# A change to a kernel

A Trainium2 kernel in raw Bass. Each change is traced through the code before it is run; then its result is given, and at the end why.

## The inputs

The reference program's inputs, by name, type and shape:

~~~text
x: float32 [2500, 512]
src: int32 [40000]
dst: int32 [40000]
L0_gnn_W: float32 [512, 512]
L0_gnn_b_w: float32 [512]
L0_gnn_a: float32 [1024]
L0_gnn_b_a: float32 []
L0_ffn_Wg: float32 [512, 8]
L0_ffn_bg: float32 [8]
L0_ffn_W1: float32 [8, 512, 256]
L0_ffn_b1: float32 [8, 256]
L0_ffn_W2: float32 [8, 256, 512]
L0_ffn_b2: float32 [8, 512]
~~~

## The kernel

This version passes the check below. Parts that the changes do not touch are left out, as marked.

~~~python
from contextlib import ExitStack
import concourse.bass as bass
from concourse import mybir
P = 128
F32 = mybir.dt.float32
F32R = mybir.dt.float32r
BF16 = mybir.dt.bfloat16
I32 = mybir.dt.int32
I16 = mybir.dt.int16
ALU = mybir.AluOpType
ACT = mybir.ActivationFunctionType
AX = mybir.AxisListType
EPS = 1e-5
SLOPE = 0.2
FINITE = 3.0e38
def gnn_moe_kernel(nc, x, src, dst, gnn_W, gnn_b_w, gnn_a, gnn_b_a, Wg, bg, W1, b1, W2, b2, out):
    N, D = x.shape
    E = src.shape[0]
    KT = D // P
    NT = -(-N // P)
    LAST = N - (NT - 1) * P
    NTN = NT * P
    CH = -(-E // P)
    CJ = -(-CH // P)
    GC = 2
    RING = 16
    U = 4
    NG = -(-CH // GC)
    GC_LAST = CH - GC * (NG - 1)
    NGR = -(-NG // RING) * RING
    SR = U
    BACK = 2
    HD = D // 2
    HALF = HD + 1
    ROW = 2 * HALF + 2
    ONE, S_SRC = HD, 2 * HALF - 1
    NX, F = W1.shape[0], W1.shape[2]
    HF = F // P
    ITEMS = 2 * NT
    TILES = (2 * N + NX * (P - 1)) // P
    ROUNDS = -(-TILES // 4)
    ROUNDS_MIN = -(-(-(-2 * N // P)) // 4)
    YR = 4
    LAG = YR + 2
    table = nc.dram_tensor("node_table", [NTN, ROW], F32).ap()
    xn_table = nc.dram_tensor("xn_table", [NTN, D], F32).ap()
    result = nc.dram_tensor("result", [NTN + YR * P, D], F32).ap()
    with ExitStack() as ctx:
        def sb(name, shape, dt):
            return ctx.enter_context(nc.sbuf_tensor(name, shape, dt))
        def sem(name):
            return ctx.enter_context(nc.semaphore(name))
# ... lines 53 to 63 left out
        def size(shape, dt):
            n = 1
            for k in shape[1:]:
                n *= k
            return -(-n * (2 if dt in (BF16, I16) else 4) // 32) * 32
        def sg(name, shape, dt, into=None):
            top[0] += size(shape, dt)
            return (into or ctx).enter_context(nc.sbuf_tensor(name, shape, dt))
        def reach(name, end, into=None):
            if end > top[0]:
                sg(name, [P, (end - top[0]) // 4], F32, into)
            assert top[0] <= end
# ... lines 76 to 79 left out
        layer = ctx.enter_context(ExitStack())
        sg("two_slots", [P, 2 * GC, ROW], F32, layer)
        xT = sg("xT", [P, 2, 2, KT, 2 * P], F32R, layer)
        Wb = sg("Wb", [P, 2, KT, D], F32R, layer)
# ... lines 84 to 86 left out
        top[0] = ring
        rows = sg("rows", [P, RING, GC, ROW], F32, first)
        assert layer_end <= top[0]
        before = top[0]
        E1 = sg("E1", [P, 3, GC, P], F32, first)
        E2x = sg("E2x", [P, 3, GC, P], F32, first)
        Wt = sg("Wt", [P, 3, GC, P], F32, first)
        S = sg("S", [P, SR + 1, GC, P], F32, first)
        reach("edges_end", before + 14 * 4 * P * 4, first)
        after = top[0]
        sdst_b = sg("sdst_b", [P, NTN], F32, first)
        lane = sg("lane", [P, SR + 1, GC], F32, first)
        node_id = sg("node_id", [P, NTN], I16, first)
        ba_b = sg("ba_b", [P, 1], F32, first)
        srcT = sg("srcT", [P, NG * GC], I32, first)
        dstT = sg("dstT", [P, NG * GC], F32, first)
        ch_mm = sg("ch_mm", [P, 2, CJ], F32, first)
        window = sg("window", [1, NGR + BACK], I32, first)
# ... lines 105 to 153 left out
        need = sg("need", [1, 4 * ROUNDS], I32)
        gi = sg("gi", [P, YR, 1], I32)
        si = sg("si", [P, YR, 1], I32)
        b1_b = sg("b1_b", [P, NX, F], F32)
        layer = ctx.enter_context(ExitStack())
        second = top[0]
        xn2 = sg("xn2", [P, 2, 2, D], F32, layer)
        xnT = sg("xnT", [P, 2, KT, 2, P], F32, layer)
        layer.close()
        top[0] = second
        b2_b = sg("b2_b", [P, NX, D], F32)
        logT = sg("logT", [NX, 2, 2 * P], F32)
        Wg_sb = sg("Wg_sb", [P, KT, NX], F32)
        bg_c = sg("bg_c", [NX, 1], F32)
        count_i = sg("count_i", [P, P], I32)
        count = sg("count", [P, P], F32)
        count_b = sg("count_b", [P, P], BF16)
        part_i = sg("part_i", [P, 1], I32)
        order_i = sg("order_i", [P, NX], I32)
        order = sg("order", [P, NX], F32)
        order_v = sg("order_v", [P, NT, NX], F32)
        first_i = sg("first_i", [P, 2, NT], I32)
        first_b = sg("first_b", [P, ITEMS], BF16)
        part1 = sg("part1", [P, 1], F32)
        beyond = sg("beyond", [P, 4 * ROUNDS], F32)
        beyond_i = sg("beyond_i", [P, 4 * ROUNDS], I32)
        valid = sg("valid", [P, 2, NT], F32)
        below = sg("below", [P, P], F32)
        all_1 = sg("all_1", [P, P], F32)
        prob = sg("prob", [P, 2, NT], F32)
        score = sg("score", [P, NT, NX], F32)
        pr = sg("pr", [P, NT, NX], F32)
        pick = sg("pick", [P, NT, NX], F32)
        red = sg("red", [P, NT], F32)
        choice = sg("choice", [P, NX, 2, NT], F32)
        rank = sg("rank", [P, NX, ITEMS], F32)
        zeros = sg("zeros", [P, NX * ITEMS], F32)
        per = sg("per", [P, 7, NX], F32)
        per_i = sg("per_i", [P, NX], I32)
        pos = sg("pos", [P, ITEMS], F32)
        pos_i = sg("pos_i", [P, 3, ITEMS], I32)
        pos_f = sg("pos_f", [P, 2, ITEMS], F32)
        prob_b = sg("prob_b", [P, 3, ITEMS], BF16)
        prob_r = sg("prob_r", [P, 2, ITEMS], F32)
        inv = sg("inv", [P, 3, TILES], F32)
        ends = sg("ends", [1, TILES, NX], F32)
        end_n = sg("end_n", [1, TILES], F32)
        begun = sg("begun", [1, 4 * ROUNDS, NX], F32)
        first_tile = sg("first_tile", [1, 4 * ROUNDS], F32)
        turn = sg("turn", [1, YR], I32)
        adds_i = sg("adds_i", [1, 4 * ROUNDS, YR], I32)
        adds_f = sg("adds_f", [1, 4 * ROUNDS, YR], F32)
        place_i = sg("place_i", [1, YR], I32)
        pair = [ctx.enter_context(nc.psum_tensor(f"ps{i}", [P, 2, 512], F32)) for i in range(4)]
        ps = [pair[i // 2][:, i % 2, :] for i in range(8)]
        psT = [[ps[2 * s], ps[2 * s + 1]] for s in range(2)]
        ps_h = [[ps[4], ps[5]], [ps[6], ps[7]]]
        ps_edge = ps_h[1]
        ps_d = [ps[3], ps[2], ps[4], ps[5], ps[7]]
        assert 4 * len(ps_d) - 4 <= NT - 2 and NT <= 4 * len(ps_d)
        ps_agg = pair[0:3]
        ps_E2, ps_id = ps[6][:, 0:GC * P].rearrange("p (c n) -> p c n", c=GC), ps[7][:, 0:P]
        ps_logT = [ps[6], ps[7]]
        ps_logit, ps_sum, ps_inv, ps_share = ps[4], ps[5], ps[6], ps[7]
        ps_lo = [ps[2], ps[3]]
        ps_x, ps_hT, ps_hid, ps_y = ps[0], ps[1], [ps[2], ps[3]], [ps[4], ps[5]]
        def halves(ap):
            return ap.rearrange("p (a d) -> p a d", a=2)
        def x_of(t):
            return x_all[:, bass.ds(t, 1), :].rearrange("p t d -> p (t d)")
        def features(t):
            return acc[:, bass.ds(t, 1), :, 0:HD].rearrange("p t a d -> p (t a) d")
        ld_x = [[sem(f"ld_x{s}{j}") for j in range(2)] for s in range(2)]
        ld_W, ld_edge, ld_par = sem("ld_W"), sem("ld_edge"), sem("ld_par")
        x_pad, pads, ident_ok, ids_ok, zeros_ok = sem("x_pad"), sem("pads"), sem("ident_ok"), sem("ids_ok"), sem("zeros_ok")
        dv = sem("dv_setup")
        W_hi, W_ok, cst_ok, edges_f, edges_ps, edges_ok = (sem(n) for n in (
            "W_hi", "W_ok", "cst_ok", "edges_f", "edges_ps", "edges_ok"))
        mm_ps, win_ok, mm_ok = sem("mm_ps"), sem("win_ok"), sem("mm_ok")
        stats_ok, std_ok, rstd_ok, xn_ok = (sem(n) for n in ("stats_ok", "std_ok", "rstd_ok", "xn_ok"))
        xT_ps, xT_hi, xT_lo = sem("xT_ps"), sem("xT_hi"), sem("xT_lo")
        h_ps, row_ok, d_ps, d_ok = (sem(n) for n in ("h_ps", "row_ok", "d_ps", "d_ok"))
        dot_ok, s_ok, s_dst_ok = sem("dot_ok"), sem("s_ok"), sem("s_dst_ok")
        st_row = [[sem(f"st_row{s}{j}") for j in range(2)] for s in range(2)]
        got = [sem(f"got{r}") for r in range(RING)]
        exp_ok, id_ok = sem("exp_ok"), sem("id_ok")
        max_ok = [sem("max_ok0"), sem("max_ok1")]
        S_ok, agg_ok = sem("S_ok"), sem("agg_ok")
        xexp_ok, xmax_ok, xS_ok, xagg_ok = (sem(n) for n in ("xexp_ok", "xmax_ok", "xS_ok", "xagg_ok"))
        acc_ok, added, xadded = sem("acc_ok"), sem("added"), sem("xadded")
        st_xn = [[sem(f"st_xn_{s}{j}") for j in range(2)] for s in range(2)]
        ld_b = sem("ld_b")
        ld_late, ld_W1 = sem("ld_late"), sem("ld_W1")
        ld_W2 = [sem(f"ld_W2_{e}") for e in range(NX)]
        W2_hi_ok, W2_lo_ps, W2_lo_ok, hidT_lo = sem("W2_hi_ok"), sem("W2_lo_ps"), sem("W2_lo_ok"), sem("hidT_lo")
        minus_ok = sem("minus_ok")
        x1_ok, stats2_ok, aggr2_ok, std2_ok, rstd2_ok, xn2_ok = (sem(n) for n in (
            "x1_ok", "stats2_ok", "aggr2_ok", "std2_ok", "rstd2_ok", "xn2_ok"))
        xnT_ps, xnT_ok, logT_ps, logT_ok, logit_ps = (sem(n) for n in (
            "xnT_ps", "xnT_ok", "logT_ps", "logT_ok", "logit_ps"))
        shift_ok, exp2_ok, cnt_ok, cnt_ps = sem("shift_ok"), sem("exp2_ok"), sem("cnt_ok"), sem("cnt_ps")
        hot_v_ok, hot_ok, hot_p_ok = sem("hot_v_ok"), sem("hot_ok"), sem("hot_p_ok")
        inv_ps, share_ps, src_ok, routed = sem("inv_ps"), sem("share_ps"), sem("src_ok"), sem("routed")
        consts_ok, share_ok = sem("consts_ok"), sem("share_ok")
        st_x1 = sem("st_x1")
        gi_ok, si_ok = sem("gi_ok"), sem("si_ok")
        got_x = [sem(f"got_x{r}") for r in range(YR)]
        put_y = [sem(f"put_y{r}") for r in range(YR)]
        need_ok, add_free = sem("need_ok"), sem("add_free")
        x_ps, x_ok, hid_ps, hid_ok, gelu_ok, hidT_ps, hidT_ok, y_ps, yb_ok, y_ok = (sem(n) for n in (
            "x_ps", "x_ok", "hid_ps", "hid_ok", "gelu_ok", "hidT_ps", "hidT_ok", "y_ps", "yb_ok", "y_ok"))
        st_out = sem("st_out")
        def experts(eng, regs, i):
            eng.load(regs, expert_of[0:1, bass.ds(i, len(regs))])
        def expert_in(eng, reg):
            return nc.s_assert_within(eng.snap(reg), 0, NX - 1,
                                      skip_runtime_bounds_check_because="the table's words are built so")
        def over_steps(eng, step):
            for u in range(4):
                step(u, u % 2)
            with eng.Fori(2, NT // 4 - 1) as i:
                for s in range(2):
                    step(2 * i + s, s)
            for u in range(NT // 2 - 2, NT // 2 + 2):
                step(u, u % 2)
        def over_tiles(eng, regs, step):
            def some(i, n, at):
                if regs:
                    experts(eng, regs[0:n + 1], i)
                for k in range(n):
                    step(at + k, i + k, regs[k + 1] if regs else None, regs[k] if regs else None,
                         (True, at + k >= 1, at + k >= 2))
            some(0, 4, 0)
# ... lines 287 to 292 left out
            for k in range(2):
                step(k, 4 * n_rounds + k, regs[k + 1] if regs else None, regs[k] if regs else None,
                     (False, k == 0, True))
            return n_rounds
        def slot_count(m, r):
            return 16 * (m // YR) + 16 if isinstance(m, int) else 4 * (m - r % YR) + 16
        def rounds_in(eng):
            reg = eng.alloc_register("rounds")
            eng.load([reg], rounds[0:1, 0:1])
            more = nc.s_assert_within(eng.snap(reg) & 7, 0, ROUNDS - ROUNDS_MIN,
                                      skip_runtime_bounds_check_because="so many items there are")
            return eng.snap(more + ROUNDS_MIN)
        def window_words(eng, regs, i, back=0, each=RING):
            eng.load(regs, window[0:1, bass.ds(each * i + BACK - back, len(regs))])
        def field(word, shift, mask, most):
            return nc.s_assert_within((word >> shift) & mask if shift else word & mask, 0, most,
                                      skip_runtime_bounds_check_because="the table's words are built so")
        def tile_in(word):
            return field(word, 0, 31, NT - 1)
        def extra_in(word):
            return field(word, 5, 31, NT - 1)
        def before_in(word):
            return field(word, 10, 4095, NG * NT)
        def tile_of(value):
            return nc.s_assert_within(value, 0, NT - 1, skip_runtime_bounds_check_because="a tile of the window")
        block = ctx.enter_context(nc.Block())
        @block.sync
        def _(sp):
            def load_x(u, s, j):
                if u is not None:
                    tile = x[0:(NT - 1) * P, :].rearrange("(t p) d -> t p d", p=P)[bass.ds(2 * u + j, 1)]
                    sp.dma_start(x_all[:, bass.ds(2 * u + j, 1), :].rearrange("p t d -> p (t d)"),
                                 tile.rearrange("t p d -> (t p) d")).then_inc(ld_x[s][j], 16)
                else:
                    sp.wait_ge(x_pad, 1)
                    sp.dma_start(x_all[0:LAST, NT - 1, :], x[(NT - 1) * P:N, :]).then_inc(ld_x[s][j], 16)
            def store_rows(u, s, i):
                sp.wait_ge(s_ok, u + 1)
                for j in range(2):
                    sp.wait_ge(row_ok, 2 * u + j + 1)
                    sp.dma_start(table[bass.ds((2 * u + j) * P, P), :], rows[:, s, j, :])\
                        .then_inc(st_row[s][j], 16)
# ... lines 335 to 338 left out
            load_x(1, 1, 1)
            full = (CH - 1) * P if E % P else E
            sp.wait_ge(pads, 1)
            for k, e in enumerate((src, dst)):
# ... lines 343 to 353 left out
            def load_ahead(u, s, last=False):
                for j in range(2):
                    sp.wait_ge(xn_ok, 2 * (u - 2) + j + 1)
                    load_x(*((None, s, j) if last and j == 1 else (u, s, j)))
            load_ahead(2, 0)
            with sp.Fori(0, 3) as i:
# ... lines 360 to 370 left out
            def store_xn(u, s):
                for j in range(2):
                    sp.wait_ge(xn2_ok, 2 * u + j + 1)
                    sp.dma_start(xn_table[bass.ds((2 * u + j) * P, P), :], xn2[:, s, j, :]).then_inc(st_xn[s][j], 16)
            def load_W1(e):
                sp.dma_start(W1_e[:, bass.ds(e, 1), :, :].rearrange("p e k f -> p (e k) f"),
                             W1.rearrange("e (k p) f -> p e k f", p=P)[:, bass.ds(e, 1)]
                             .rearrange("p e k f -> p (e k) f")).then_inc(ld_W1, 16)
            def load_W2(e):
                sp.dma_start(W2_e[:, e, :, :], W2[e].rearrange("(k p) d -> p k d", p=P)).then_inc(ld_W2[e], 16)
            def x_step(u, s):
                sp.wait_ge(x1_ok, 2 * u + 2)
                for j in range(2):
                    sp.dma_start(halves(result[bass.ds((2 * u + j) * P, P), :]), features(2 * u + j)).then_inc(st_x1, 16)
                store_xn(u, s)
# ... lines 386 to 412 left out
        def _(pool):
# ... lines 414 to 421 left out
            nc.gpsimd.memset(rows[:, 0:2, :, ROW - 1:ROW], 0.0).then_inc(pads, 1)
            nc.gpsimd.iota(node_id[:, :], pattern=[[1, NTN]], base=0, channel_multiplier=0)
            nc.gpsimd.memset(acc[:, :, :, :], 0.0).then_inc(ids_ok, 1)
            def gather(g):
                if g >= RING - 1:
                    pool.wait_ge(agg_ok, g - RING + 2)
                for c in range(GC if g < NG - 1 else GC_LAST):
                    nc.gpsimd.indirect_dma_start(
                        out=rows[:, g % RING, c, :], out_offset=None, in_=table,
                        in_offset=bass.IndirectOffsetOnAxis(ap=srcT[:, GC * g + c:GC * g + c + 1], axis=0))\
                        .then_inc(got[g % RING], 16)
            pool.wait_ge(edges_ok, 2)
            for s in range(2):
# ... lines 435 to 463 left out
            def copy_gi(i, r):
                nc.gpsimd.tensor_copy(gi[:, r, :], src_row[:, bass.ds(i, 1)]).then_inc(gi_ok, 1)
            def copy_si(i, r):
                nc.gpsimd.tensor_copy(si[:, r, :], dst_row[:, bass.ds(i, 1)]).then_inc(si_ok, 1)
            words = [pool.alloc_register(f"pool_need{k}") for k in range(YR)]
            def needs(i):
                pool.load(words, need[0:1, bass.ds(i, YR)])
            def adds_needed(k):
                word = pool.snap(words[k])
                return [pool.snap((place & 240) + 16) for place in (word << 4, word, word >> 4, word >> 8)]
# ... lines 474 to 476 left out
                def wait_to_add():
                    counts = adds_needed((r - LAG) % YR)
                    pool.wait_ge(y_ok, i - LAG + 1)
                    for k in range(YR):
                        pool.wait_ge(put_y[k], counts[k])
                    pool.sem_inc(add_free, 1)
# ... lines 483 to 534 left out
        def _(pe):
            regs = [pe.alloc_register(f"pe_window{k}") for k in range(RING)]
            pe.wait_ge(ident_ok, 1)
            def edge_columns(k):
                for j in range(CJ):
                    m = pe.transpose(ps_edge[k][:, j * P:(j + 1) * P], edge_f[:, k, j, :], ident[:, :])
                m.then_inc(edges_ps, 1)
            def transposes(u, s):
                for j in range(2):
                    pe.wait_ge(xn_ok, 2 * u + j + 1)
                    for k in range(KT):
                        m = pe.transpose(psT[s][k // 2][:, (k % 2) * 2 * P + j * P:(k % 2) * 2 * P + (j + 1) * P],
                                         xn[:, s, j, k * P:(k + 1) * P], ident[:, :])
                m.then_inc(xT_ps, 1)
# ... lines 549 to 586 left out
            for b in range(len(ps_d)):
                last = b == len(ps_d) - 1
                pe.wait_ge(s_dst_ok, NT // 2 if last else NT // 2 - 1)
                if last:
                    pe.wait_ge(row_ok, NT)
                for t in range(4 * b, min(4 * b + 4, NT)):
                    m = pe.matmul(ps_d[b][:, (t - 4 * b) * P:(t - 4 * b + 1) * P],
                                  s_dst[:, t:t + 1].to_broadcast([P, P]), ident[:, :], start=True, stop=True)
                m.then_inc(d_ps, 1)
            def sums(q, w, r, n=GC):
                for c in range(n):
                    for a in range(2):
                        m = pe.matmul(ps_agg[q][:, a, 0:HALF], S[:, w, c, :], rows[:, r, c, a * HALF:(a + 1) * HALF],
                                      start=(c == 0), stop=(c == n - 1))
                return m
            def group(g, r, i, chunks=GC):
                pe.wait_ge(S_ok, g + 1)
                if not (isinstance(g, int) and g < 2):
                    pe.wait_ge(added, g - 1)
                sums(r % 2, r % SR, r, chunks).then_inc(agg_ok, 1)
                word = pe.snap(regs[r])
                extra = pe.snap(extra_in(word))
                with pe.If(extra > 0):
                    before = pe.snap(before_in(word))
                    with pe.Fori(0, extra) as n:
                        pe.wait_ge(xS_ok, before + n + 2)
                        pe.wait_ge(xadded, before + n + 1)
                        sums(2, SR, r, chunks).then_inc(xagg_ok, 1)
# ... lines 615 to 618 left out
            window_words(pe, regs, 0)
            for r in range(RING):
                group(r, r, 0)
            with pe.Fori(1, NG // RING) as i:
                window_words(pe, regs, i)
                for r in range(RING):
                    group(RING * i + r, r, i)
            window_words(pe, regs, NG // RING)
            for g in range(NG // RING * RING, NG):
                group(g, g % RING, NG // RING, GC if g < NG - 1 else GC_LAST)
            def normal_T(u, s):
                for j in range(2):
                    pe.wait_ge(xn2_ok, 2 * u + j + 1)
                    if j == 0 and not (isinstance(u, int) and u < 2):
                        pe.wait_ge(xnT_ok, u - 1)
                    for k in range(KT):
                        m = pe.transpose(psT[s][j][:, k * P:(k + 1) * P], xn2[:, s, j, k * P:(k + 1) * P], ident[:, :])
                m.then_inc(xnT_ps, 1)
            def logits(u, s):
                pe.wait_ge(xnT_ok, u + 1)
                if not (isinstance(u, int) and u < 2):
                    pe.wait_ge(logT_ok, u - 1)
                for k in range(KT):
                    m = pe.matmul(ps_logT[s][0:NX, 0:2 * P], Wg_sb[:, k, :],
                                  xnT[:, s, k, :, :].rearrange("p j n -> p (j n)"), start=(k == 0), stop=(k == KT - 1))
                m.then_inc(logT_ps, 1)
            def logits_of_nodes(u, s):
                pe.wait_ge(logT_ok, u + 1)
                for j in range(2):
                    m = pe.matmul(ps_logit[:, bass.ds((2 * u + j) * NX, NX)], logT[:, s, j * P:(j + 1) * P],
                                  ident[0:NX, 0:NX], start=True, stop=True)
                m.then_inc(logit_ps, 1)
            def route_step(u, s):
                peeled = isinstance(u, int)
                if not (peeled and u >= NT // 2):
                    normal_T(u, s)
                if not (peeled and (u < 1 or u > NT // 2)):
                    logits(u - 1, 1 - s)
                if not (peeled and u < 2):
                    logits_of_nodes(u - 2, s)
# ... lines 659 to 661 left out
            def W2_low(e):
                pe.wait_ge(W2_hi_ok, e + 1)
                for k in range(HF):
                    if e:
                        pe.wait_ge(W2_lo_ok, HF * (e - 1) + k + 1)
                    pe.matmul(ps_lo[k][:, :], ident[:, :], W2_e[:, e, k, :], start=True, stop=False)
                    pe.matmul(ps_lo[k][:, :], minus_i[:, :], W2_hi[:, e, k, :], start=False, stop=True).then_inc(W2_lo_ps, 1)
# ... lines 669 to 687 left out
            def shares(v):
                pe.wait_ge(hot_p_ok, v + 1)
                for t in range(ITEMS):
                    m = pe.matmul(ps_share[:, 0:TILES], hot_r[:, t, :], hot_p[:, v, t, :],
                                  start=(t == 0 and v == 0), stop=(t == ITEMS - 1 and v == 2))
                if v == 2:
                    m.then_inc(share_ps, 1)
# ... lines 695 to 737 left out
            def tile_count(n, i):
                return 16 * (n // YR + 1) if isinstance(n, int) else 4 * (n - i % YR) + 16
            shares(0)
            pe.wait_ge(routed, 1)
# ... lines 742 to 745 left out
        @block.scalar
        def _(act):
            regs = [act.alloc_register(f"act_window{k}") for k in range(RING)]
            def std_of(u, s):
                act.wait_ge(stats_ok, u + 1)
                nc.scalar.activation(std[:, s, :], mv[:, s, :, 1], ACT.Sqrt, bias=eps[:, :]).then_inc(std_ok, 1)
            def high_xT(u, s):
                act.wait_ge(xT_ps, u + 1)
                if not (isinstance(u, int) and u < 2):
                    act.wait_ge(h_ps, 2 * u - 2)
                for b in range(2):
                    m = nc.scalar.activation(xT[:, s, 0, 2 * b:2 * b + 2, :].rearrange("p k n -> p (k n)"),
                                             psT[s][b][:, :], ACT.Copy)
                m.then_inc(xT_hi, 1)
            def normal(u, s):
                for j in range(2):
                    act.wait_ge(rstd_ok, 4 * u + 4)
                    if not (isinstance(u, int) and u < 2):
                        act.wait_ge(xT_ps, u - 1)
                    nc.scalar.activation(xn[:, s, j, :], x_of(2 * u + j), ACT.Identity, bias=shift[:, s, j:j + 1],
                                         scale=rstd[:, s, j:j + 1]).then_inc(xn_ok, 1)
            std_of(0, 0)
            normal(0, 0)
            act.wait_ge(ld_W, 16)
            nc.scalar.activation(Wb[:, 0, :, :], Wf[:, :, :], ACT.Copy).then_inc(W_hi, 1)
            std_of(1, 1)
            normal(1, 1)
            high_xT(0, 0)
            def scores(u, s, i):
                if not (isinstance(u, int) and u < 2):
                    for j in range(2):
                        act.wait_ge(st_row[s][j], 16 * i)
                act.wait_ge(dot_ok, 4 * u + 4)
                for k, scale in enumerate((1.0, SLOPE)):
                    m = nc.scalar.activation(rows[:, s, 0:2, S_SRC + k:S_SRC + k + 1], s_dot[:, s, 0, :].unsqueeze(2),
                                             ACT.Identity, bias=cst2[:, k:k + 1], scale=scale)
                m.then_inc(s_ok, 1)
                nc.scalar.activation(s_dst[:, bass.ds(2 * u, 2)], s_dot[:, s, 1, :], ACT.Copy).then_inc(s_dst_ok, 1)
            def step(u, s, i, ahead):
                high_xT(u + 1, 1 - s)
                if not (isinstance(u, int) and u < 1):
                    scores(u - 1, 1 - s, i)
                if ahead > 1:
                    std_of(u + 2, s)
                    normal(u + 2, s)
            step(0, 0, 0, 2)
            act.wait_ge(cst_ok, 1)
            step(1, 1, 0, 2)
            step(2, 0, 0, 2)
            with act.Fori(1, NT // 4 - 2) as i:
                step(2 * i + 1, 1, i, 2)
                step(2 * i + 2, 0, i, 2)
            step(NT // 2 - 3, 1, NT // 4 - 2, 2)
            step(NT // 2 - 2, 0, NT // 4 - 2, 1)
            scores(NT // 2 - 2, 0, NT // 4 - 1)
            scores(NT // 2 - 1, 1, NT // 4 - 1)
            for b in range(len(ps_d)):
                act.wait_ge(d_ps, b + 1)
                n = min(4, NT - 4 * b) * P
                nc.scalar.activation(sdst_b[:, 4 * b * P:4 * b * P + n], ps_d[b][:, 0:n], ACT.Copy).then_inc(d_ok, 1)
            def weights(q, r, tile, n=GC):
                low = E2x[:, 0, :, :] if q == 2 else ps_E2
                for k, (e, scale) in enumerate(((E1[:, q, :, :], 1.0), (low, SLOPE))):
                    for c in range(n):
                        bias = rows[:, r, c, S_SRC + k:S_SRC + k + 1]
                        m = nc.scalar.activation(e[:, c, :], sdst_b[:, bass.ds(tile * P, P)], ACT.Exp,
                                                 bias=bias, scale=scale)
                return m
            def extras(r, chunks):
                word = act.snap(regs[r])
                extra = act.snap(extra_in(word))
                with act.If(extra > 0):
                    tile, before = act.snap(tile_in(word)), act.snap(before_in(word))
                    with act.Fori(0, extra) as n:
                        act.wait_ge(xmax_ok, before + n + 1)
                        weights(2, r, tile_of(tile + n + 1), chunks).then_inc(xexp_ok, 1)
            def group(r, i, chunks=GC):
                tile = act.snap(tile_in(act.snap(regs[r])))
                act.wait_ge(max_ok[(r + 1) % 2], RING // 2 * i + (r + 1) // 2 + 1)
                act.wait_ge(got[r], 16 * GC * (i + 1) if chunks == GC else 16 * (GC * i + chunks))
                weights(r % 2, r, tile, chunks).then_inc(exp_ok, 1)
                extras(r, chunks)
            act.wait_ge(d_ok, len(ps_d))
            act.wait_ge(win_ok, 2)
            act.wait_ge(cst_ok, 1)
            nc.scalar.activation(spare[:, 2:3], cst2[:, 0:1], ACT.Exp)
            with act.Fori(0, NG // RING) as i:
                window_words(act, regs, i)
                for r in range(RING):
                    group(r, i)
            window_words(act, regs, NG // RING)
            for r in range(NG % RING):
                group(r, NG // RING, GC if r < NG % RING - 1 else GC_LAST)
            def std2_of(u, s):
                act.wait_ge(aggr2_ok, u + 1)
                nc.scalar.activation(std[:, s, :], mv[:, s, :, 1], ACT.Sqrt, bias=eps[:, :]).then_inc(std2_ok, 1)
            def xn_of(u, s):
                act.wait_ge(rstd2_ok, 2 * u + 2)
                for j in range(2):
                    if not (isinstance(u, int) and u < 2):
                        if j == 0:
                            act.wait_ge(xnT_ps, u - 1)
                        act.wait_ge(st_xn[s][j], 16 * (u // 2) if isinstance(u, int) else u * 8 - 8 * s)
                    nc.scalar.activation(halves(xn2[:, s, j, :]), features(2 * u + j), ACT.Identity,
                                         bias=shift[:, s, j:j + 1], scale=rstd[:, s, j:j + 1]).then_inc(xn2_ok, 1)
            def xnT_of(u, s):
                act.wait_ge(xnT_ps, u + 1)
                if not (isinstance(u, int) and u < 2):
                    act.wait_ge(logT_ps, u - 1)
                for j in range(2):
                    m = nc.scalar.activation(xnT[:, s, :, j, :], psT[s][j].rearrange("p (k n) -> p k n", k=KT), ACT.Copy)
                m.then_inc(xnT_ok, 1)
            def logT_of(u, s):
                act.wait_ge(logT_ps, u + 1)
                if not (isinstance(u, int) and u < 2):
                    act.wait_ge(logit_ps, u - 1)
                nc.scalar.activation(logT[:, s, :], ps_logT[s][0:NX, 0:2 * P], ACT.Identity, bias=bg_c[:, :])\
                    .then_inc(logT_ok, 1)
            def route_step(u, s):
                peeled = isinstance(u, int)
                if not (peeled and u >= NT // 2 - 1):
                    std2_of(u + 1, 1 - s)
                if not (peeled and u >= NT // 2):
                    xn_of(u, s)
                if not (peeled and (u < 1 or u > NT // 2)):
                    xnT_of(u - 1, 1 - s)
                if not (peeled and u < 2):
                    logT_of(u - 2, s)
            act.wait_ge(acc_ok, 1)
            act.wait_ge(ld_late, 16 * 2)
            std2_of(0, 0)
            over_steps(act, route_step)
            act.wait_ge(shift_ok, 1)
            nc.scalar.activation(pr[:, :, :], score[:, :, :], ACT.Exp).then_inc(exp2_ok, 1)
            def share_of(m, r):
                if not (isinstance(m, int) and m < YR):
                    act.wait_ge(put_y[r], slot_count(m, r))
                act.wait_ge(yb_ok, m + 1)
                nc.scalar.activation(y[:, r, :], y_b[:, r % 2, :], ACT.Copy, scale=share[:, bass.ds(m, 1)])\
                    .then_inc(y_ok, 1)
# ... lines 886 to 909 left out
            def W2_low(e):
                for k in range(HF):
                    act.wait_ge(W2_lo_ps, HF * e + k + 1)
                    nc.scalar.activation(W2_e[:, e, k, :].bitcast(F32R), ps_lo[k][:, :], ACT.Copy).then_inc(W2_lo_ok, 1)
# ... lines 914 to 928 left out
        def _(dve):
            regs = [dve.alloc_register(f"dve_window{k}") for k in range(U + BACK)]
            n_dv = [0]
            def link(ins):
                n_dv[0] += 1
                ins.then_inc(dv, 1)
                dve.wait_ge(dv, n_dv[0])
            nc.vector.memset(zero_r[:, :], 0.0)
            for k, count_ in enumerate((max_ok[0], max_ok[1], xmax_ok, xS_ok)):
                nc.vector.memset(start[:, k:k + 1], 0.0).then_inc(count_, 1)
            link(nc.vector.memset(eps[:, :], EPS))
            def normal(u, s):
                for j in range(2):
                    dve.wait_ge(ld_x[s][j], 16 * (u // 2 + 1) if isinstance(u, int) else u * 8 + 16 - 8 * s)
                    nc.vector.bn_stats(stats[:, s, j, :], x_of(2 * u + j)).then_inc(rstd_ok, 1)
                dve.wait_ge(rstd_ok, 4 * u + 2)
                nc.vector.memset(spare[:, s:s + 1], 0.0)
                for j in range(2):
                    m = nc.vector.bn_aggr(mv[:, s, j, :], stats[:, s, j, :])
                m.then_inc(stats_ok, 1)
            def rstd_of(u, s):
                if not (isinstance(u, int) and u < 2):
                    dve.wait_ge(xn_ok, 2 * u - 2)
                dve.wait_ge(std_ok, u + 1)
                nc.vector.reciprocal(rstd[:, s, :], std[:, s, :]).then_inc(rstd_ok, 1)
                dve.wait_ge(rstd_ok, 4 * u + 3)
                nc.vector.scalar_tensor_tensor(out=shift[:, s, :], in0=mv[:, s, :, 0], scalar=-1.0, in1=rstd[:, s, :],
                                               op0=ALU.mult, op1=ALU.mult).then_inc(rstd_ok, 1)
            def low_xT(u, s):
                dve.wait_ge(xT_hi, u + 1)
                for b in range(2):
                    m = nc.vector.tensor_tensor(xT[:, s, 1, 2 * b:2 * b + 2, :].rearrange("p k n -> p (k n)"),
                                                psT[s][b][:, :],
                                                xT[:, s, 0, 2 * b:2 * b + 2, :].rearrange("p k n -> p (k n)").bitcast(F32),
                                                ALU.subtract)
                m.then_inc(xT_lo, 1)
# ... lines 965 to 973 left out
                        dve.wait_ge(s_dst_ok, u - 1)
                    for k in range(2):
                        nc.vector.tensor_tensor_reduce(
                            halves(junk[:, 2 * k + j, :]), halves(rows[:, s, j, 0:2 * HALF])[:, :, 0:HD],
                            halves(a_b[:, 1 - k, :]), 1.0, 0.0, ALU.mult, ALU.add,
                            s_dot[:, s, k, j:j + 1]).then_inc(dot_ok, 1)
            normal(0, 0)
            rstd_of(0, 0)
            normal(1, 1)
            rstd_of(1, 1)
            dve.wait_ge(W_hi, 1)
            nc.vector.tensor_tensor(Wb[:, 1, :, :], Wf[:, :, :], Wb[:, 0, :, :].bitcast(F32), ALU.subtract).then_inc(W_ok, 1)
            low_xT(0, 0)
            dve.wait_ge(ld_par, 48)
            nc.vector.tensor_copy(cst2[:, 0:1], ba_b[:, :])
            nc.vector.tensor_scalar(cst2[:, 1:2], ba_b[:, :], SLOPE, None, ALU.mult).then_inc(cst_ok, 1)
            dve.wait_ge(cst_ok, 1)
            dve.wait_ge(ld_edge, 16 * 6)
            nc.vector.tensor_copy(edge_f[:, :, :, :], edge_i[:, :, :, :]).then_inc(edges_f, 1)
            dve.wait_ge(pads, 2)
            def step(u, s, i, ahead):
                if ahead > 1:
                    normal(u + 2, s)
                if ahead:
                    low_xT(u + 1, 1 - s)
                if ahead > 1:
                    rstd_of(u + 2, s)
                node_rows(u, s, i)
            step(0, 0, 0, 2)
            dve.wait_ge(edges_f, 1)
            for k, column in enumerate((srcT, dstT)):
                dve.wait_ge(edges_ps, k + 1)
                nc.vector.tensor_copy(column[:, :], ps_edge[k][:, 0:NG * GC]).then_inc(edges_ok, 1)
            for k in range(2):
                m = nc.vector.tensor_reduce(ch_mm[:, k, :], edge_f[:, 1, :, :], AX.X, (ALU.min, ALU.max)[k])
            m.then_inc(mm_ok, 1)
            step(1, 1, 0, 2)
            step(2, 0, 1, 2)
            with dve.Fori(1, NT // 4 - 2) as i:
                step(2 * i + 1, 1, i, 2)
                step(2 * i + 2, 0, i + 1, 2)
            step(NT // 2 - 3, 1, NT // 4 - 2, 2)
            step(NT // 2 - 2, 0, NT // 4 - 1, 1)
            step(NT // 2 - 1, 1, NT // 4 - 1, 0)
            dve.wait_ge(mm_ps, 1)
            for k in range(2):
                link(nc.vector.tensor_reduce(win_f[:, k, :],
                                             psT[0][k][0:1, 0:NG * GC].rearrange("o (g c) -> o g c", c=GC),
                                             AX.X, (ALU.min, ALU.max)[k]))
            link(nc.vector.tensor_scalar(win_i[:, :, :], win_f[:, :, :], float(N - 1), None, ALU.min))
            link(nc.vector.tensor_single_scalar(win_i[:, :, :], win_i[:, :, :], 7, ALU.arith_shift_right))
            link(nc.vector.tensor_tensor(win_n[:, 0, :], win_i[:, 1, :], win_i[:, 0, :], ALU.subtract))
            link(nc.vector.tensor_tensor_scan(win_n[:, 1, :], win_n[:, 0, :], zero_r[:, :], 0.0, ALU.add, ALU.add))
            link(nc.vector.memset(win_w[:, :, :], 0.0))
            nc.vector.scalar_tensor_tensor(out=win_w[:, 0, BACK:NG + BACK], in0=win_n[:, 0, :], scalar=32.0,
                                           in1=win_i[:, 0, :], op0=ALU.mult, op1=ALU.add)
            link(nc.vector.tensor_copy(win_w[:, 1, BACK + 1:NG + BACK], win_n[:, 1, 0:NG - 1]))
            nc.vector.scalar_tensor_tensor(out=window[:, :], in0=win_w[:, 1, :], scalar=1024.0, in1=win_w[:, 0, :],
                                           op0=ALU.mult, op1=ALU.add).then_inc(win_ok, 2)
            def largest(q, n=GC):
                return nc.vector.scalar_tensor_tensor(out=Wt[:, q, 0:n, :], in0=E1[:, q, 0:n, :], scalar=FINITE,
                                                      in1=(E2x[:, 0, 0:n, :] if q == 2 else ps_E2[:, 0:n, :]), op0=ALU.min, op1=ALU.max)
            def lanes(w, g, tile):
                return nc.vector.tensor_tensor(lane[:, w, :], dstT[:, bass.ds(GC * g, GC)],
                                               node_id[:, bass.ds(tile * P, 1)].to_broadcast([P, GC]), ALU.subtract)
            def masked(q, w, n=GC):
                for c in range(n):
                    m = nc.vector.scalar_tensor_tensor(
                        out=S[:, w, c, :], in0=ps_id[:, :], scalar=lane[:, w, c:c + 1],
                        in1=Wt[:, q, c, :], op0=ALU.is_equal, op1=ALU.mult)
                return m
            def add(q, tile, count):
                a = acc[:, bass.ds(tile, 1), :, :].rearrange("p t a d -> p (t a) d")
                nc.vector.tensor_tensor(a, a, ps_agg[q][:, :, 0:HALF], ALU.add).then_inc(count, 1)
            def settle(sem_, at):
                dve.wait_ge(sem_, at)
                nc.vector.memset(spare[:, 0:1], 0.0)
            def weigh_extra(g, tile, at, chunks):
                dve.wait_ge(xS_ok, at)
                dve.wait_ge(xexp_ok, at)
                lanes(SR, g, tile)
                largest(2, chunks).then_inc(xmax_ok, 1)
                dve.wait_ge(xmax_ok, at + 1)
                masked(2, SR, chunks).then_inc(xS_ok, 1)
            def add_extra(n_added, tile, at):
                if n_added is not None:
                    dve.wait_ge(added, n_added)
                dve.wait_ge(xagg_ok, at + 1)
                add(2, tile, xadded)
                settle(xadded, at + 1)
            last_tile = dve.alloc_register("last_extra_tile")
            dve.reg_mov(last_tile, 0)
            def extras(g, n_added, word, chunks):
                extra = dve.snap(extra_in(word))
                with dve.If(extra > 0):
                    tile, before = dve.snap(tile_in(word)), dve.snap(before_in(word))
                    add_extra(n_added, tile_of(dve.snap(last_tile)), before)
                    weigh_extra(g, tile_of(tile + 1), before + 1, chunks)
                    with dve.If(extra > 1):
                        with dve.Fori(1, extra) as n:
                            add_extra(n_added, tile_of(tile + n), before + n)
                            weigh_extra(g, tile_of(tile + n + 1), before + n + 1, chunks)
                    dve.reg_mov(last_tile, tile + extra)
            def step_of_group(g, r, i, first=False, chunks=GC):
                word, word_before = dve.snap(regs[r + BACK]), dve.snap(regs[r])
                dve.wait_ge(exp_ok, g + 1)
                if not (first and r < 2):
                    dve.wait_ge(S_ok, g - 1)
                tile = dve.snap(tile_in(word))
                lanes(r % SR, g, tile)
                largest(r % 2, chunks).then_inc(max_ok[r % 2], 1)
                dve.wait_ge(max_ok[r % 2], U // 2 * i + r // 2 + 2)
                masked(r % 2, r % SR, chunks).then_inc(S_ok, 1)
                if not (first and r < 2):
                    add_group(g - 2, r % 2, word_before, first and r < 3)
                extras(g, None if first and r < 2 else g - 1, word, chunks)
            def add_group(g, q, word, first=False):
                if not first:
                    dve.wait_ge(added, g)
                tile = dve.snap(tile_in(word))
                dve.wait_ge(agg_ok, g + 1)
                add(q, tile, added)
            dve.wait_ge(row_ok, NT)
            dve.wait_ge(d_ok, len(ps_d))
            nc.vector.memset(ps_agg[2][:, :, 0:HALF], 0.0).then_inc(xagg_ok, 1)
            dve.wait_ge(win_ok, 2)
            dve.wait_ge(ids_ok, 1)
            nc.vector.tensor_copy(ps_id[:, :], node_id[:, 0:P]).then_inc(id_ok, 1)
            dve.wait_ge(id_ok, 1)
            dve.wait_ge(edges_ok, 2)
            window_words(dve, regs, 0, BACK, U)
            for r in range(U):
                step_of_group(r, r, 0, first=True)
            with dve.Fori(1, NG // U) as i:
                window_words(dve, regs, i, BACK, U)
                for r in range(U):
                    step_of_group(U * i + r, r, i)
            window_words(dve, regs, NG // U, BACK, U)
            for r in range(NG % U):
                step_of_group(NG // U * U + r, r, NG // U, chunks=GC if r < NG % U - 1 else GC_LAST)
            add_group(NG - 2, NG % 2, dve.snap(regs[NG % U + BACK - 2]))
            last_word = dve.snap(regs[NG % U + BACK - 1])
            add_group(NG - 1, (NG - 1) % 2, last_word)
            dve.wait_ge(added, NG)
            add_extra(None, tile_of(dve.snap(last_tile)), before_in(last_word) + extra_in(last_word))
            dve.wait_ge(agg_ok, NG)
            den = acc[:, :, 0, ONE]
            link(nc.vector.tensor_single_scalar(rden[:, :], den, 0.0, ALU.is_equal))
            link(nc.vector.tensor_tensor(rden[:, :], rden[:, :], den, ALU.add))
            link(nc.vector.reciprocal(rden[:, :], rden[:, :]))
            nc.vector.memset(spare[:, 0:1], 0.0).then_inc(acc_ok, 1)
            def x1_of(u, s):
                for j in range(2):
                    a = features(2 * u + j)
                    nc.vector.scalar_tensor_tensor(out=a, in0=a, scalar=rden[:, bass.ds(2 * u + j, 1)],
                                                   in1=halves(x_of(2 * u + j)), op0=ALU.mult, op1=ALU.add).then_inc(x1_ok, 1)
                dve.wait_ge(x1_ok, 2 * u + 2)
                nc.vector.memset(spare[:, 0:1], 0.0)
                for j in range(2):
                    a = features(2 * u + j)
                    m = nc.vector.bn_stats(stats[:, s, j, :], a)
                m.then_inc(stats2_ok, 1)
                if not (isinstance(u, int) and u < 2):
                    dve.wait_ge(rstd2_ok, 2 * u - 2)
                dve.wait_ge(stats2_ok, u + 1)
                nc.vector.memset(spare[:, 1:2], 0.0)
                for j in range(2):
                    m = nc.vector.bn_aggr(mv[:, s, j, :], stats[:, s, j, :])
                m.then_inc(aggr2_ok, 1)
            def normal2(u, s):
                dve.wait_ge(std2_ok, u + 1)
                if not (isinstance(u, int) and u < 2):
                    dve.wait_ge(xn2_ok, 2 * u - 2)
                nc.vector.reciprocal(rstd[:, s, :], std[:, s, :]).then_inc(rstd2_ok, 1)
                dve.wait_ge(rstd2_ok, 2 * u + 1)
                nc.vector.scalar_tensor_tensor(out=shift[:, s, :], in0=mv[:, s, :, 0], scalar=-1.0, in1=rstd[:, s, :],
                                               op0=ALU.mult, op1=ALU.mult).then_inc(rstd2_ok, 1)
            x1_of(0, 0)
            def two_steps(i):
                x1_of(2 * i + 1, 1)
                normal2(2 * i, 0)
                x1_of(2 * i + 2, 0)
                normal2(2 * i + 1, 1)
            two_steps(0)
            with dve.Fori(1, NT // 4 - 1) as i:
                two_steps(i)
            x1_of(NT // 2 - 1, 1)
            normal2(NT // 2 - 2, 0)
            normal2(NT // 2 - 1, 1)
            V = nc.vector
# ... lines 1164 to 1172 left out
            def bc_t(ap):
                return ap.unsqueeze(2).to_broadcast([P, NT, NX])
            dve.wait_ge(logit_ps, NT // 2)
            logit = ps_logit[:, 0:NT * NX].rearrange("p (t e) -> p t e", e=NX)
            link(V.tensor_reduce(red[:, :], logit, AX.X, ALU.max))
            V.tensor_tensor(score[:, :, :], logit, bc_t(red[:, :]), ALU.subtract).then_inc(shift_ok, 1)
            dve.wait_ge(exp2_ok, 1)
# ... lines 1180 to 1182 left out
            for c in range(2):
                chosen = choice[:, :, c, :].rearrange("p e t -> p t e")
                link(V.tensor_reduce(prob[:, c, :], pr[:, :, :], AX.X, ALU.max))
                link(V.tensor_tensor(pick[:, :, :], pr[:, :, :], bc_t(prob[:, c, :]), ALU.is_equal))
                link(V.tensor_tensor(pick[:, :, :], pick[:, :, :], order_v[:, :, :], ALU.mult))
                link(V.tensor_reduce(red[:, :], pick[:, :, :], AX.X, ALU.max))
                link(V.tensor_tensor(chosen, by_order, bc_t(red[:, :]), ALU.is_equal))
                if c == 0:
# ... lines 1191 to 1234 left out
            dve.wait_ge(inv_ps, 1)
            V.tensor_scalar(src_row[:, 0:TILES], ps_inv[:, 0:TILES], -1.0, 0.0, ALU.add, ALU.max).then_inc(src_ok, 1)
            V.tensor_scalar(inv[:, 0, :], ps_inv[:, 0:TILES], -1.0, 0.0, ALU.add, ALU.max)
            link(V.scalar_tensor_tensor(out=inv[:, 1, :], in0=ps_inv[:, 0:TILES], scalar=0.0, in1=beyond[:, 0:TILES],
                                        op0=ALU.is_equal, op1=ALU.mult))
            V.tensor_tensor(dst_row[:, 0:TILES], inv[:, 0, :], inv[:, 1, :], ALU.add)
            link(V.tensor_single_scalar(rounds[:, 1:2], per[0:1, 3, NX - 1:NX], 3.0 - 4 * ROUNDS_MIN, ALU.add))
            V.tensor_single_scalar(rounds[:, 0:1], rounds[:, 1:2], 2, ALU.arith_shift_right)
            V.tensor_single_scalar(expert_of[:, 2:TILES + 2], end_n[:, :], float(NX - 1), ALU.min)
            V.memset(spare[:, 0:1], 0.0).then_inc(routed, 1)
            prob_f = prob[:, :, :].rearrange("p c t -> p (c t)")
# ... lines 1246 to 1250 left out
            def hot_share(v):
                V.tensor_tensor(hot_p[:, v, :, :], hot_t[:, :, :],
                                prob_b[:, v, :].unsqueeze(2).to_broadcast([P, ITEMS, TILES]), ALU.mult)\
                    .then_inc(hot_p_ok, 1)
# ... lines 1255 to 1257 left out
            def shares():
                dve.wait_ge(share_ps, 1)
                V.tensor_copy(share[:, 0:TILES], ps_share[:, 0:TILES]).then_inc(share_ok, 1)
            def tiles_begun():
                starts = per[0:1, 5, :].unsqueeze(1).to_broadcast([1, n_tiles, NX])
                link(V.tensor_tensor(begun[:, :, :], starts,
                                     count[0:1, 0:n_tiles].unsqueeze(2).to_broadcast([1, n_tiles, NX]), ALU.is_le))
                link(V.tensor_tensor(begun[:, :, :], begun[:, :, :], starts, ALU.mult))
                link(V.tensor_reduce(first_tile[:, :], begun[:, :, :], AX.X, ALU.max))
            def adds_to_wait_for():
                link(V.tensor_tensor(adds_i[:, :, :], first_tile[:, :].unsqueeze(2).to_broadcast([1, n_tiles, YR]),
                                     turn[:, :].unsqueeze(1).to_broadcast([1, n_tiles, YR]), ALU.add))
                link(V.tensor_single_scalar(adds_i[:, :, :], adds_i[:, :, :], 2, ALU.arith_shift_right))
                link(V.tensor_tensor(adds_f[:, :, :], adds_i[:, :, :],
                                     place_i[:, :].unsqueeze(1).to_broadcast([1, n_tiles, YR]), ALU.mult))
                link(V.tensor_reduce(first_tile[:, :], adds_f[:, :, :], AX.X, ALU.add))
                V.tensor_copy(need[:, :], first_tile[:, :]).then_inc(need_ok, 1)
# ... lines 1275 to 1303 left out
_INS = ["x", "src", "dst", "L0_gnn_W", "L0_gnn_b_w", "L0_gnn_a", "L0_gnn_b_a", "L0_ffn_Wg", "L0_ffn_bg",
        "L0_ffn_W1", "L0_ffn_b1", "L0_ffn_W2", "L0_ffn_b2"]
def kernel(**inputs):
# ... lines 1307 to 1312 left out
    for name in _INS:
# ... lines 1314 to 1317 left out
        args.append(nc.dram_tensor(f"in_{name}_dram", a.shape, _mybir.dt.from_np(a.dtype), kind="ExternalInput").ap())
    shape = _np.shape(inputs["x"])
    args.append(nc.dram_tensor("out_0_dram", shape, _mybir.dt.float32, kind="ExternalOutput").ap())
# ... lines 1321 to 1324 left out
~~~

## The check

Each version is built for the chip and then run in the instruction-level simulator with its race detector on. The run must end, and the outputs must be finite and agree with the reference within bounds. A version can fail by a data race, a semaphore race, a deadlock, NaN or inf, wrong values, a read of memory that it has not written, or a refusal by the build. The simulator fills memory that was never written with NaN and refuses most reads of bytes that still belong to an earlier tile.

## Change 1, to the kernel above

~~~diff
--- before.py
+++ after.py
@@ -212,7 +212,7 @@
         ps_d = [ps[3], ps[2], ps[4], ps[5], ps[7]]
         assert 4 * len(ps_d) - 4 <= NT - 2 and NT <= 4 * len(ps_d)
         ps_agg = pair[0:3]
-        ps_E2, ps_id = ps[6][:, 0:GC * P].rearrange("p (c n) -> p c n", c=GC), ps[7][:, 0:P]
+        ps_E2 = [ps[6 + q][:, 0:GC * P].rearrange("p (c n) -> p c n", c=GC) for q in range(2)]
         ps_logT = [ps[6], ps[7]]
         ps_logit, ps_sum, ps_inv, ps_share = ps[4], ps[5], ps[6], ps[7]
         ps_lo = [ps[2], ps[3]]
@@ -804,7 +804,7 @@
                 n = min(4, NT - 4 * b) * P
                 nc.scalar.activation(sdst_b[:, 4 * b * P:4 * b * P + n], ps_d[b][:, 0:n], ACT.Copy).then_inc(d_ok, 1)
             def weights(q, r, tile, n=GC):
-                low = E2x[:, 0, :, :] if q == 2 else ps_E2
+                low = E2x[:, 0, :, :] if q == 2 else ps_E2[q]
                 for k, (e, scale) in enumerate(((E1[:, q, :, :], 1.0), (low, SLOPE))):
                     for c in range(n):
                         bias = rows[:, r, c, S_SRC + k:S_SRC + k + 1]
@@ -821,7 +821,7 @@
                         weights(2, r, tile_of(tile + n + 1), chunks).then_inc(xexp_ok, 1)
             def group(r, i, chunks=GC):
                 tile = act.snap(tile_in(act.snap(regs[r])))
-                act.wait_ge(max_ok[(r + 1) % 2], RING // 2 * i + (r + 1) // 2 + 1)
+                act.wait_ge(max_ok[r % 2], RING // 2 * i + r // 2 + 1)
                 act.wait_ge(got[r], 16 * GC * (i + 1) if chunks == GC else 16 * (GC * i + chunks))
                 weights(r % 2, r, tile, chunks).then_inc(exp_ok, 1)
                 extras(r, chunks)
@@ -1032,14 +1032,14 @@
                                            op0=ALU.mult, op1=ALU.add).then_inc(win_ok, 2)
             def largest(q, n=GC):
                 return nc.vector.scalar_tensor_tensor(out=Wt[:, q, 0:n, :], in0=E1[:, q, 0:n, :], scalar=FINITE,
-                                                      in1=(E2x[:, 0, 0:n, :] if q == 2 else ps_E2[:, 0:n, :]), op0=ALU.min, op1=ALU.max)
+                                                      in1=(E2x[:, 0, 0:n, :] if q == 2 else ps_E2[q][:, 0:n, :]), op0=ALU.min, op1=ALU.max)
             def lanes(w, g, tile):
                 return nc.vector.tensor_tensor(lane[:, w, :], dstT[:, bass.ds(GC * g, GC)],
                                                node_id[:, bass.ds(tile * P, 1)].to_broadcast([P, GC]), ALU.subtract)
             def masked(q, w, n=GC):
                 for c in range(n):
                     m = nc.vector.scalar_tensor_tensor(
-                        out=S[:, w, c, :], in0=ps_id[:, :], scalar=lane[:, w, c:c + 1],
+                        out=S[:, w, c, :], in0=node_id[:, 0:P], scalar=lane[:, w, c:c + 1],
                         in1=Wt[:, q, c, :], op0=ALU.is_equal, op1=ALU.mult)
                 return m
             def add(q, tile, count):
@@ -1098,8 +1098,6 @@
             nc.vector.memset(ps_agg[2][:, :, 0:HALF], 0.0).then_inc(xagg_ok, 1)
             dve.wait_ge(win_ok, 2)
             dve.wait_ge(ids_ok, 1)
-            nc.vector.tensor_copy(ps_id[:, :], node_id[:, 0:P]).then_inc(id_ok, 1)
-            dve.wait_ge(id_ok, 1)
             dve.wait_ge(edges_ok, 2)
             window_words(dve, regs, 0, BACK, U)
             for r in range(U):
~~~

### Trace

1. Hunks in order.
 - `ps_E2` becomes a list of two views, banks 6 and 7, each `[P, 2, 128]` fp32, 1024 bytes. `ps_id` in bank 7 goes.
 - `weights`: for q 0 or 1, `low` is `ps_E2[q]`.
 - ACT `group`: waits on `max_ok[r % 2]` at `8*i + r//2 + 1`.
 - `largest`: `in1` is `ps_E2[q][:, 0:n, :]`.
 - `masked`: `in0` is `node_id[:, 0:P]`, I16 in SBUF.
 - The copy into `ps_id`, its `id_ok` increment and the wait on it go.

2. Does the new ACT wait protect the half it overwrites? DVE's setup memsets put both `max_ok` at 1, and `largest(r % 2, chunks).then_inc(max_ok[r % 2], 1)` adds one per group of that parity.
 - g=0: `max_ok[0]` >= 1, met by setup. g=1: `max_ok[1]` >= 1, likewise.
 - g=2: `max_ok[0]` >= 2, so `largest` of g=0 is done. g=3: `max_ok[1]` >= 2, so g=1 is done.
 - g=16 (i=1, r=0): `max_ok[0]` >= 9, which is setup plus groups 0, 2, ..., 14. g=17 needs `max_ok[1]` >= 9, reached at g=15.
 - The remainder uses i = `NG // RING` with the same formula.
 Each group therefore waits for `largest(g-2)`, the last reader of both `E1[:, q]` and `ps_E2[q]`. That wait closes both overwrites.

3. DVE side: `dve.wait_ge(exp_ok, g + 1)` precedes `largest`. ACT is strict FIFO by the Trainium skill's PSUM page, and the increment sits on the last `activation` of `weights`, so both halves are written. DVE's own wait, `U // 2 * i + r // 2 + 2`, gives 2 at g=0, 2 at g=1, 3 at g=2, and 4 at g=4 (2+0+2). These match setup plus completed `largest` calls, including the current one. Only DVE increments these semaphores, so no foreign increment can meet a wait.

4. Can ACT and DVE meet in one bank? The skill's PSUM page makes any two engines on one bank and quadrant a collision. While DVE reads bank 6 for g=0, ACT may write bank 7 for g=1. Bank 6 is next written at g=2, after `max_ok[0]` reaches 2. A middle trip, g=9, writes bank 7 at `max_ok[1]` >= 5, after g=7. The old second occupant, `ps_id`, would have collided in bank 7, but `masked` now reads only SBUF and `add` reads banks 0 to 5.

5. Who used bank 7 before g=1? `ps_h[1][1]`, `ps_edge[1]` and `ps_d[4]`. The last block of `ps_d` waits `pe.wait_ge(row_ok, NT)`, behind the row work. ACT reads it and then waits `act.wait_ge(d_ok, len(ps_d))` before any group. The `ps_edge[1]` read increments `edges_ok` on DVE long before its final `row_ok`. Part of `node_rows` is left out; the printed `row_ok` gate is the one that also freed this bank for `ps_d`.

6. Who uses banks 6 and 7 afterwards? `logits` writes `ps_logT[s]` after `xnT_ok`, which needs ACT past `act.wait_ge(acc_ok, 1)`. DVE raises `acc_ok` after the last `largest`. Closed.

7. Is `node_id[:, 0:P]` the same data, written in time? The `iota` has step 1 and channel multiplier 0, so columns 0 to 127 hold 0 to 127 on every partition, as the copied `ps_id` did. The following Pool memset increments `ids_ok`. Each Q7 core takes its share in order and completion needs all eight, so this covers the iota. `dve.wait_ge(ids_ok, 1)` remains. `node_id` lives in `first`, and `lanes` reads it through the last group as well. The following `masked` feeds S to PE, and the final `agg_ok` leads to `acc_ok`. The code for early loads into that space is partly left out.

8. Is the operand legal? Both tensor inputs of `masked` are SBUF starting at partition 0, so no quadrant mismatch arises. VectorE converts integers to fp32, exact at this size, and `lanes` already mixes I16 with fp32. The scalar remains fp32 `[P, 1]`. `largest` has one PSUM input only. The port shared with GpSimd can cost time, not results.

9. Does ACT running two groups ahead break rows, extras or Wt? `gather` for g=16 waits `agg_ok` >= 2; PE gets there only after g=0's sums and extras. Extras still share `E2x` under `xmax_ok`, and DVE reaches them once `exp_ok` of that group, already issued, is up. `Wt[:, q]` is guarded by `S_ok` >= g-1: g=2 waits 1, so `masked(0)` is done. No cycle appears.

10. Removed pair: no printed line other than the removed one waits on `id_ok`, or names `ps_id`. PE lines 615 to 618 are left out and cannot be judged.

11. No fault found. The riskiest access is ACT's write of bank 7 for odd groups; `act.wait_ge(max_ok[r % 2], ...)` closes it against DVE, and the `d_ok` wait against setup. The forecast is a pass.

Verdict before the run: it passes the check (chance of passing: 90 in 100).

### Result

The version passed the check.

## Why change 1 passed

A near version failed with a data race:

~~~text
PsumBankConflict: PSUM bank conflict (core 0): Activation WRITE(ps3) and the earlier DVE READ(ps3) both use PSUM bank 6, partitions 0-31, and nothing orders them: the earlier instruction is DVE instruction #218 and engine Activation is only synchronized with DVE instructions through #214.
[cut]
~~~

From that version to this one:

~~~diff
--- before.py
+++ after.py
@@ -213,6 +213,5 @@
         assert 4 * len(ps_d) - 4 <= NT - 2 and NT <= 4 * len(ps_d)
         ps_agg = pair[0:3]
-        ps_E2 = [ps[6][:, q * GC * P:(q + 1) * GC * P].rearrange("p (c n) -> p c n", c=GC) for q in range(2)]
-        ps_id = ps[7][:, 0:P]
+        ps_E2 = [ps[6 + q][:, 0:GC * P].rearrange("p (c n) -> p c n", c=GC) for q in range(2)]
         ps_logT = [ps[6], ps[7]]
         ps_logit, ps_sum, ps_inv, ps_share = ps[4], ps[5], ps[6], ps[7]
@@ -1041,5 +1040,5 @@
                 for c in range(n):
                     m = nc.vector.scalar_tensor_tensor(
-                        out=S[:, w, c, :], in0=ps_id[:, :], scalar=lane[:, w, c:c + 1],
+                        out=S[:, w, c, :], in0=node_id[:, 0:P], scalar=lane[:, w, c:c + 1],
                         in1=Wt[:, q, c, :], op0=ALU.is_equal, op1=ALU.mult)
                 return m
@@ -1100,6 +1099,4 @@
             dve.wait_ge(win_ok, 2)
             dve.wait_ge(ids_ok, 1)
-            nc.vector.tensor_copy(ps_id[:, :], node_id[:, 0:P]).then_inc(id_ok, 1)
-            dve.wait_ge(id_ok, 1)
             dve.wait_ge(edges_ok, 2)
             window_words(dve, regs, 0, BACK, U)
~~~

The easiest break is ACT's `weights` for one group meeting DVE's `largest` for the group before. `act.wait_ge(max_ok[r % 2], RING // 2 * i + r // 2 + 1)` reaches back two groups: g=1 needs only the setup count on `max_ok[1]`, g=2 needs `largest` of g=0. `largest(g-1)` may therefore still read while ACT writes g. The line `ps_E2 = [ps[6 + q]...` keeps this sound: neighbours use banks 6 and 7, and a bank is rewritten only after its own parity's last read.

The near version has the same wait, since the diff leaves it alone, but held both halves in `ps[6]`. Columns were disjoint and the bank was one. The message reports ACT writing and DVE reading bank 6, with DVE #218 later than the last ordered #214; #218 is likely the previous group's `largest`. The deciding rule, in the Trainium skill's PSUM page and in the message, goes by bank, not address.

Bank 7 must also be free of DVE's `ps_id` reads. `in0=node_id[:, 0:P]` moves them to SBUF, holding the same 0 to 127, ordered by `dve.wait_ge(ids_ok, 1)`. Two banks with `ps_id` left in `ps[7]` is not run. The unchanged kernel, with one `ps_E2`, was protected by `max_ok[(r + 1) % 2]`, which waits for `largest(g-1)`.

On a chip. No chip run of this version is shown, and a pass in the simulator leaves that open.

The trace in hindsight. The forecast was right. Step 4 decided it, with the counts of step 2: it named same-bank access by two engines as the hazard, placed neighbouring groups in banks 6 and 7, and saw that `ps_id` in bank 7 would have collided. The counts recompute: 9 at g=16 and g=17, 5 at g=9, 4 for DVE's own wait at g=4. Steps 5, 7 and 10 touched left-out lines (`node_rows`, the early loads, PE lines 615 to 618) and said so; the pass shows no fault there in the simulator. Step 11 ranked ACT's bank 7 write as riskiest, while the near run failed in bank 6, by the same two-group lead.

To carry over. When a double-buffered PSUM operand gets a wait that reaches back two uses, check that the two buffers lie in different banks (or at least different quadrants) and that no other tensor still read or written by another engine shares either bank and quadrant; disjoint columns do not suffice.
